# A change to a kernel

A Trainium2 kernel in raw Bass. Each change is traced through the code before it is run; then its result is given, and at the end why.

## The reference

~~~python
import numpy as np
import jax
import jax.numpy as jnp
def _softmax(x, axis=-1):
    return jax.nn.softmax(x, axis=axis)
def _gelu(x):
    return jax.nn.gelu(x, approximate=True)
def _silu(x):
    return jax.nn.silu(x)
def _sigmoid(x):
    return jax.nn.sigmoid(x)
def _layernorm(x, axis=-1, eps=1e-05):
    m = jnp.mean(x, axis=axis, keepdims=True)
    v = jnp.var(x, axis=axis, keepdims=True)
    return (x - m) / jnp.sqrt(v + eps)
def _scatter_add(tgt, idx, src, axis=0):
    return tgt.at[idx].add(src)
def _segment_sum(src, seg, n):
    return jax.ops.segment_sum(src, seg, n)
kernel_name = 'mk_adj_resnorm_d1_adj_r2_01b828'
def setup_inputs(seed: int=0):
    np.random.seed(seed)
    _w = jnp.asarray
    def _rec_inputs():
        import jax
        import jax.numpy as jnp
        _gk = jax.random.key(seed)
        x = -0.0005207 + 1.001 * jax.random.normal(jax.random.fold_in(_gk, 1), (8192, 128), jnp.float32)
        _a = jax.random.bernoulli(jax.random.fold_in(_gk, 2), 0.000488281, (8192, 8192))
        _a = jnp.logical_or(_a, jnp.eye(8192, dtype=bool))
        _af = _a.astype(jnp.float32)
        _af = _af * jax.random.uniform(jax.random.fold_in(_gk, 3), (8192, 8192), jnp.float32, 0.05, 1)
        adj = _af
        return (x, adj)
    x, adj = _rec_inputs()
    def _L0_gnn_setup():
        import jax, jax.numpy as jnp
        import numpy as np
        N, IN_C, OUT_C = (4096, 128, 128)
        key = jax.random.key(seed)
        k1, k2, k3 = jax.random.split(key, 3)
        x = jax.random.normal(k1, (N, IN_C), dtype=jnp.float32)
        adj = jax.random.uniform(k2, (N, N), dtype=jnp.float32)
        limit = float(np.sqrt(6.0 / (IN_C + OUT_C)))
        weight = jax.random.uniform(k3, (IN_C, OUT_C), dtype=jnp.float32, minval=-limit, maxval=limit)
        bias = jnp.zeros((OUT_C,), dtype=jnp.float32)
        return {'x': x, 'adj': adj, 'weight': weight, 'bias': bias}
    _L0_gnn_all = _L0_gnn_setup()
    _L0_gnn_in = {k: v for k, v in _L0_gnn_all.items() if k in ('weight', 'bias')}
    del _L0_gnn_all
    return {'x': x, 'adj': adj, 'L0_gnn_weight': _L0_gnn_in['weight'], 'L0_gnn_bias': _L0_gnn_in['bias']}
def reference(x, adj, L0_gnn_weight, L0_gnn_bias):
    import jax
    import jax.numpy as jnp
    def _L0_gnn_ref(x, adj, weight, bias):
        import jax, jax.numpy as jnp
        import numpy as np
        N, IN_C, OUT_C = (4096, 128, 128)
        deg = jnp.sum(adj, axis=1)
        d = deg ** (-0.5)
        d = jnp.where(jnp.isinf(d), 0.0, d)
        adj_norm = d[:, None] * adj * d[None, :]
        support = x @ weight
        out = adj_norm @ support + bias
        return out
    x = _layernorm(x + _L0_gnn_ref(x, adj, L0_gnn_weight, L0_gnn_bias), axis=-1)
    return x
_drawn_inputs = setup_inputs
def setup_inputs(seed=0):
    import zlib
    import numpy as np
    out = dict(_drawn_inputs(seed))
    spreads = {'L0_gnn_bias': (0.0, 0.1)}
    factors = {}
    for name, (base, spread) in spreads.items():
        noise = np.random.default_rng([zlib.crc32(name.encode()), seed]).standard_normal(out[name].shape)
        drawn = base * np.exp(spread * noise) if base else spread * noise
        out[name] = jnp.asarray(drawn.astype(out[name].dtype))
    for name, factor in factors.items():
        out[name] = (out[name] * factor).astype(out[name].dtype)
    return out
~~~

## The kernel

This version passes the check below.

~~~python
import concourse.bass as bass
from concourse import mybir
from contextlib import ExitStack
def normalized_adjacency_layernorm(nc, adj_t, x, x_t, weight, bias, out):
    f32 = mybir.dt.float32
    ALU = mybir.AluOpType
    ACT = mybir.ActivationFunctionType
    P = 128
    N, C = x.shape
    TILE = adj_t.shape[-1]
    KB = TILE // P
    NT = N // TILE
    CELLS = KB * TILE
    EPS = 1e-5
    F32_MAX = 3.4028234e38
    BAND = 3
    RING = 6
    LEAD = 4
    BANKS = 5
    PARKED = NT - 1 - BAND
    def load_order(row):
        lead = min(LEAD, row)
        only_summed = list(range(NT - 1, row + BAND, -1))
        waiting = list(range(min(row + BAND, NT - 1), row - 1, -1))
        at_once = list(range(row - 1, -1, -1))
        return only_summed + at_once[:lead] + waiting + at_once[lead:]
    def multiplied_at_once(row):
        return range(row - 1, -1, -1)
    def waited_for(col):
        return range(max(0, col - BAND), col + 1)
    def adds_through(row, position):
        return row * (NT - 1) + max(position, 1)
    band_slot = [RING + d * (d + 1) // 2 for d in range(BAND + 1)]
    SLOTS = RING + (BAND + 1) * (BAND + 2) // 2
    TURNS = NT + PARKED
    FIRST_DONE = NT - 1 - BAND
    def row_of(turn):
        return turn if turn < NT else NT + PARKED - 1 - turn
    products = []
    for i in range(NT):
        products += [(i, j) for j in multiplied_at_once(i)]
        products += [(k, i) for k in waited_for(i)]
    for t in range(NT, TURNS):
        products += [(t, j) for j in range(row_of(t) + BAND + 1, NT)]
    product_no = {p: n for n, p in enumerate(products)}
    first_of = {t: min(n for n, p in enumerate(products) if p[0] == t) for t in range(TURNS)}
    last_of = {t: max(n for n, p in enumerate(products) if p[0] == t) for t in range(TURNS)}
    loads = []
    slot_of, load_count = {}, {}
    uses, free_after = [0] * SLOTS, [(0, 0)] * SLOTS
    passing = 0
    for t in range(TURNS):
        if t == NT:
            second_ring = sorted(range(SLOTS), key=lambda s: free_after[s][1])
            passing = 0
        for pos, j in enumerate(load_order(t) if t < NT else range(row_of(t) + BAND + 1, NT)):
            if t >= NT:
                slot = second_ring[passing % SLOTS]
                passing += 1
            elif 0 <= j - t <= BAND:
                slot = band_slot[j - t] + t % (j - t + 1)
            else:
                slot = passing % RING
                passing += 1
            uses[slot] += 1
            loads.append((t, j, slot, free_after[slot]))
            slot_of[t, j], load_count[t, j] = slot, uses[slot]
            free_after[slot] = (adds_through(t, pos) if t < NT else 0,
                                product_no[t, j] + 1 if (t, j) in product_no else 0)
    with ExitStack() as ctx:
        def sb(name, shape, dt=f32):
            return ctx.enter_context(nc.sbuf_tensor(name, shape, dt))
        def ps(name, shape):
            return ctx.enter_context(nc.psum_tensor(name, shape, f32))
        def sem(name):
            return ctx.enter_context(nc.semaphore(name))
        tiles = sb("tiles", [P, SLOTS, CELLS])
        scaled = sb("scaled", [P, NT * KB, C])
        parked = sb("parked", [P, PARKED, TILE])
        sums = sb("sums", [P, 2, CELLS])
        xt_in = sb("xt_in", [P, 2, TILE])
        w_in = sb("w_in", [P, C])
        ident = sb("ident", [P, P])
        bias_in = sb("bias_in", [P, C])
        ones = sb("ones", [P, 1])
        minus_half = sb("minus_half", [P, KB])
        zeros = sb("zeros", [P, KB])
        degree = sb("degree", [P, NT, KB])
        d = sb("d", [P, NT, KB])
        is_inf = sb("is_inf", [P, KB], mybir.dt.int32)
        z_sum = sb("z_sum", [P, 2, KB])
        minus_mean = sb("minus_mean", [P, 2, KB])
        square_sum = sb("square_sum", [P, 2, KB])
        variance = sb("variance", [P, 2, KB])
        rstd = sb("rstd", [P, 2, KB])
        shift = sb("shift", [P, 2, KB])
        whole_t = sums[:, 0, 0:2 * TILE].rearrange("p (b i) -> p b i", b=2)
        z = sums[:, 0, 2 * TILE:4 * TILE].rearrange("p (b i c) -> p b i c", b=2, c=C)
        x_in = sums[:, 1, 0:2 * TILE].rearrange("p (b i c) -> p b i c", b=2, c=C)
        squares = sums[:, 1, 2 * TILE:3 * TILE].rearrange("p (i c) -> p i c", c=C)
        acc = [ps(f"acc{b}", [P, TILE]) for b in range(BANKS)]
        degree_ps = ps("degree_ps", [P, 2, KB])
        turned = [ps(f"turned{b}", [P, KB, C]) for b in range(2)]
        tile_loaded = [sem(f"tile_loaded{s}") for s in range(SLOTS)]
        xt_loaded = [sem(f"xt_loaded{b}") for b in range(2)]
        x_loaded = [sem(f"x_loaded{b}") for b in range(2)]
        y_stored = [sem(f"y_stored{b}") for b in range(2)]
        consts_loaded = sem("consts_loaded")
        consts_set = sem("consts_set")
        ident_cleared = sem("ident_cleared")
        ident_ready = sem("ident_ready")
        added = sem("added")
        multiplied = sem("multiplied")
        xw_product = sem("xw_product")
        xw_saved = sem("xw_saved")
        degree_product = sem("degree_product")
        degree_saved = sem("degree_saved")
        powered = sem("powered")
        masked = sem("masked")
        d_ready = sem("d_ready")
        scaled_ready = sem("scaled_ready")
        park_ready = sem("park_ready")
        whole_ready = sem("whole_ready")
        turned_back = sem("turned_back")
        xb_ready = sem("xb_ready")
        z_ready = sem("z_ready")
        mean_ready = sem("mean_ready")
        squared = sem("squared")
        variance_ready = sem("variance_ready")
        rstd_ready = sem("rstd_ready")
        shift_ready = sem("shift_ready")
        y_ready = sem("y_ready")
        block = ctx.enter_context(nc.Block())
        rows_of = x.rearrange("(t k p) c -> t p k c", k=KB, p=P)
        out_rows = out.rearrange("(t k p) c -> t p k c", k=KB, p=P)
        @block.sync
        def _(sp):
            sp.dma_start(w_in[:, :], weight[:, :]).then_inc(consts_loaded, 16)
            sp.dma_start(bias_in[:, :], bias.rearrange("(a c) -> a c", a=1).to_broadcast([P, C])
                         ).then_inc(consts_loaded, 16)
            for n, (t, j, slot, (adds, mults)) in enumerate(loads):
                if t < NT and (n == 0 or loads[n - 1][0] != t):
                    if t >= 2:
                        sp.wait_ge(xw_product, t - 1)
                    sp.dma_start(xt_in[:, t % 2, :], x_t[:, t * TILE:(t + 1) * TILE]
                                 ).then_inc(xt_loaded[t % 2], 16)
                if adds:
                    sp.wait_ge(added, adds)
                if mults:
                    sp.wait_ge(multiplied, mults)
                sp.dma_start(tiles[:, slot, :], adj_t[row_of(t), j]).then_inc(tile_loaded[slot], 16)
        @block.vector
        def _(dve):
            nc.vector.memset(ones[:, :], 1.0)
            nc.vector.memset(minus_half[:, :], -0.5)
            nc.vector.memset(zeros[:, :], 0.0).then_inc(consts_set, 1)
            def degree_guard(i):
                dve.wait_ge(powered, i + 1)
                nc.vector.tensor_scalar(is_inf[:, :], d[:, i, :], F32_MAX, None, ALU.is_gt
                                        ).then_inc(masked, 1)
                dve.wait_ge(masked, i + 1)
                nc.vector.copy_predicated(d[:, i, :], is_inf[:, :], zeros[:, :]).then_inc(d_ready, 1)
            for i in range(NT):
                order = load_order(i)
                for pos in range(1, NT):
                    for j in (order[0:2] if pos == 1 else order[pos:pos + 1]):
                        dve.wait_ge(tile_loaded[slot_of[i, j]], 16 * load_count[i, j])
                    total = sums[:, i % 2, :]
                    before = tiles[:, slot_of[i, order[0]], :]
                    if pos == 1:
                        if i >= 2:
                            dve.wait_ge(degree_product, i - 1)
                    else:
                        before = total
                        dve.wait_ge(added, adds_through(i, pos) - 1)
                    nc.vector.tensor_tensor(total, before, tiles[:, slot_of[i, order[pos]], :],
                                            ALU.add).then_inc(added, 1)
                    if pos == 1 and i >= 1:
                        degree_guard(i - 1)
            degree_guard(NT - 1)
            def whole(e):
                t = FIRST_DONE + e
                dve.wait_ge(multiplied, last_of[t] + 1)
                if e >= 2:
                    dve.wait_ge(turned_back, e - 1)
                if t < NT:
                    nc.vector.tensor_copy(whole_t[:, e % 2, :], acc[t % BANKS][:, :]
                                          ).then_inc(whole_ready, 1)
                else:
                    dve.wait_ge(park_ready, row_of(t) + 1)
                    nc.vector.tensor_tensor(whole_t[:, e % 2, :], acc[t % BANKS][:, :],
                                            parked[:, row_of(t), :], ALU.add).then_inc(whole_ready, 1)
            def residual(e):
                b, r = e % 2, row_of(FIRST_DONE + e)
                dve.wait_ge(x_loaded[b], 16 * (e // 2 + 1))
                if e == 0:
                    dve.wait_ge(consts_loaded, 32)
                nc.vector.tensor_tensor(x_in[:, b], x_in[:, b],
                                        bias_in[:, None, :].to_broadcast([P, KB, C]), ALU.add
                                        ).then_inc(xb_ready, 1)
                dve.wait_ge(xb_ready, e + 1)
                dve.wait_ge(turned_back, e + 1)
                if e >= 2:
                    dve.wait_ge(y_stored[b], 16 * (e // 2))
                for k in range(KB):
                    nc.vector.scalar_tensor_tensor(z[:, b, k, :], turned[b][:, k, :], d[:, r, k:k + 1],
                                                   x_in[:, b, k, :], ALU.mult, ALU.add,
                                                   accum_out=z_sum[:, b, k:k + 1]).then_inc(z_ready, 1)
                dve.wait_ge(z_ready, KB * (e + 1))
                nc.vector.tensor_scalar(minus_mean[:, b, :], z_sum[:, b, :], -1.0 / C, None, ALU.mult
                                        ).then_inc(mean_ready, 1)
            def deviation(e):
                b = e % 2
                dve.wait_ge(squared, KB * (e + 1))
                nc.vector.tensor_scalar(variance[:, b, :], square_sum[:, b, :], 1.0 / C, EPS,
                                        ALU.mult, ALU.add).then_inc(variance_ready, 1)
                dve.wait_ge(rstd_ready, e + 1)
                nc.vector.tensor_tensor(shift[:, b, :], minus_mean[:, b, :], rstd[:, b, :], ALU.mult
                                        ).then_inc(shift_ready, 1)
            whole(0)
            for e in range(NT):
                if e + 1 < NT and e < BAND:
                    whole(e + 1)
                residual(e)
                deviation(e)
                if e + 1 < NT and e >= BAND:
                    whole(e + 1)
        @block.gpsimd
        def _(pool):
            nc.gpsimd.memset(ident[:, :], 0.0).then_inc(ident_cleared, 1)
            pool.wait_ge(ident_cleared, 1)
            nc.gpsimd.affine_select(out=ident[:, :], in_=ident[:, :], compare_op=ALU.not_equal, fill=1.0,
                                    base=0, pattern=[[-1, P]], channel_multiplier=1).then_inc(ident_ready, 1)
            pool.wait_ge(consts_set, 1)
            for i in range(NT):
                pool.wait_ge(degree_saved, i + 1)
                nc.gpsimd.tensor_tensor(d[:, i, :], degree[:, i, :], minus_half[:, :], ALU.pow
                                        ).then_inc(powered, 1)
            for e in range(NT):
                pool.wait_ge(variance_ready, e + 1)
                nc.gpsimd.tensor_tensor(rstd[:, e % 2, :], variance[:, e % 2, :], minus_half[:, :], ALU.pow
                                        ).then_inc(rstd_ready, 1)
        @block.scalar
        def _(act):
            for i in range(NT):
                act.wait_ge(xw_product, i + 1)
                nc.scalar.activation(scaled[:, i * KB:(i + 1) * KB, :], turned[i % 2][:, :, :], ACT.Copy
                                     ).then_inc(xw_saved, 1)
                act.wait_ge(degree_product, i + 1)
                nc.scalar.activation(degree[:, i, :], degree_ps[:, i % 2, :], ACT.Copy).then_inc(degree_saved, 1)
                act.wait_ge(d_ready, i + 1)
                act.wait_ge(xw_saved, i + 1)
                for k in range(KB):
                    nc.scalar.activation(scaled[:, i * KB + k, :], scaled[:, i * KB + k, :], ACT.Copy,
                                         scale=d[:, i, k:k + 1]).then_inc(scaled_ready, 1)
                if BAND <= i < NT - 1:
                    act.wait_ge(multiplied, product_no[i - BAND, i] + 1)
                    nc.scalar.activation(parked[:, i - BAND, :], acc[(i - BAND) % BANKS][:, :], ACT.Copy
                                         ).then_inc(park_ready, 1)
            act.wait_ge(degree_product, NT)
            for e in range(2):
                act.dma_start(x_in[:, e], rows_of[row_of(FIRST_DONE + e)]).then_inc(x_loaded[e], 16)
            for e in range(NT):
                b, r = e % 2, row_of(FIRST_DONE + e)
                act.wait_ge(mean_ready, e + 1)
                for k in range(KB):
                    nc.scalar.activation(squares[:, k, :], z[:, b, k, :], ACT.Square,
                                         bias=minus_mean[:, b, k:k + 1],
                                         accum_out=square_sum[:, b, k:k + 1]).then_inc(squared, 1)
                if e + 2 < NT:
                    act.dma_start(x_in[:, b], rows_of[row_of(FIRST_DONE + e + 2)]).then_inc(x_loaded[b], 16)
                act.wait_ge(squared, KB * (e + 1))
                act.wait_ge(shift_ready, e + 1)
                for k in range(KB):
                    nc.scalar.activation(z[:, b, k, :], z[:, b, k, :], ACT.Identity,
                                         bias=shift[:, b, k:k + 1], scale=rstd[:, b, k:k + 1]
                                         ).then_inc(y_ready, 1)
                act.wait_ge(y_ready, KB * (e + 1))
                act.dma_start(out_rows[r], z[:, b]).then_inc(y_stored[b], 16)
            for b in range(2):
                act.wait_ge(y_stored[b], 16 * (NT // 2))
        @block.tensor
        def _(pe):
            def xw(i):
                pe.wait_ge(xt_loaded[i % 2], 16 * (i // 2 + 1))
                if i == 0:
                    pe.wait_ge(consts_loaded, 32)
                if i >= 2:
                    pe.wait_ge(xw_saved, i - 1)
                for k in range(KB):
                    last = nc.tensor.matmul(turned[i % 2][:, k, :], xt_in[:, i % 2, k * P:(k + 1) * P],
                                            w_in[:, :], start=True, stop=True)
                last.then_inc(xw_product, 1)
            def degrees(i):
                pe.wait_ge(added, (i + 1) * (NT - 1))
                if i == 0:
                    pe.wait_ge(consts_set, 1)
                if i >= 2:
                    pe.wait_ge(degree_saved, i - 1)
                for m in range(KB):
                    for k in range(KB):
                        at = k * TILE + m * P
                        last = nc.tensor.matmul(degree_ps[:, i % 2, m:m + 1], sums[:, i % 2, at:at + P],
                                                ones[:, :], start=(k == 0), stop=(k == KB - 1))
                last.then_inc(degree_product, 1)
            def multiply(t, j):
                n = product_no[t, j]
                pe.wait_ge(tile_loaded[slot_of[t, j]], 16 * load_count[t, j])
                pe.wait_ge(scaled_ready, KB * (j + 1))
                if n == first_of[t] and t >= BANKS:
                    before = t - BANKS
                    if before < FIRST_DONE:
                        pe.wait_ge(park_ready, before + 1)
                    else:
                        pe.wait_ge(whole_ready, before - FIRST_DONE + 1)
                for k in range(KB):
                    last = nc.tensor.matmul(acc[t % BANKS][:, :], scaled[:, j * KB + k, :],
                                            tiles[:, slot_of[t, j], k * TILE:(k + 1) * TILE],
                                            start=(n == first_of[t] and k == 0),
                                            stop=(n == last_of[t] and k == KB - 1))
                last.then_inc(multiplied, 1)
            def turn_back(e):
                pe.wait_ge(whole_ready, e + 1)
                if e >= 2:
                    pe.wait_ge(z_ready, KB * (e - 1))
                else:
                    pe.wait_ge(xw_saved, NT)
                if e == 0:
                    pe.wait_ge(ident_ready, 1)
                for k in range(KB):
                    last = nc.tensor.transpose(turned[e % 2][:, k, :], whole_t[:, e % 2, k * P:(k + 1) * P],
                                               ident[:, :])
                last.then_inc(turned_back, 1)
            for i in range(NT):
                xw(i)
                at_once = list(multiplied_at_once(i))
                held = 2 if i >= LEAD else 0
                for j in at_once[:len(at_once) - held]:
                    multiply(i, j)
                degrees(i)
                for j in at_once[len(at_once) - held:]:
                    multiply(i, j)
                for k in waited_for(i):
                    multiply(k, i)
                    if i == NT - 1 and k > FIRST_DONE:
                        turn_back(k - 1 - FIRST_DONE)
            for t in range(NT, TURNS):
                for m, j in enumerate(range(row_of(t) + BAND + 1, NT)):
                    multiply(t, j)
                    if m == 0:
                        turn_back(t - 1 - FIRST_DONE)
            turn_back(NT - 1)
def kernel(x, adj, L0_gnn_weight, L0_gnn_bias):
    import numpy as np
    import concourse.bacc as bacc
    from concourse import mybir
    from concourse.bass_utils import run_bass_kernel_spmd
    tile, part = 512, 128
    n, c = x.shape
    nt, kb = n // tile, tile // part
    adj = np.asarray(adj)
    x = np.ascontiguousarray(x)
    adj_t = np.ascontiguousarray(
        adj.reshape(nt, tile, nt, kb, part).transpose(0, 2, 4, 3, 1)).reshape(nt, nt, part, kb * tile)
    arrays = {
        "adj_t": adj_t, "x": x, "x_t": np.ascontiguousarray(x.T),
        "weight": np.ascontiguousarray(L0_gnn_weight), "bias": np.ascontiguousarray(L0_gnn_bias),
    }
    nc = bacc.Bacc("TRN2", target_bir_lowering=False, num_devices=1)
    aps = {name: nc.dram_tensor(name, a.shape, mybir.dt.from_np(a.dtype), kind="ExternalInput").ap()
           for name, a in arrays.items()}
    aps["adj_t"] = aps["adj_t"].rearrange("i j p (k r) -> i j p k r", k=kb)
    out = nc.dram_tensor("out", (n, c), mybir.dt.float32, kind="ExternalOutput").ap()
    normalized_adjacency_layernorm(nc, aps["adj_t"], aps["x"], aps["x_t"], aps["weight"], aps["bias"], out)
    result = run_bass_kernel_spmd(nc, [arrays], core_ids=[0])
    return result.results[0]["out"]
~~~

## The check

Each version is built for the chip and then run in the instruction-level simulator with its race detector on. The run must end, and the outputs must be finite and agree with the reference within bounds. A version can fail by a data race, a semaphore race, a deadlock, NaN or inf, wrong values, a read of memory that it has not written, or a refusal by the build. The simulator fills memory that was never written with NaN and refuses most reads of bytes that still belong to an earlier tile.

## Change 1, to the kernel above

~~~diff
--- before.py
+++ after.py
@@ -1,8 +1,9 @@
 import concourse.bass as bass
 from concourse import mybir
 from contextlib import ExitStack
-def normalized_adjacency_layernorm(nc, adj_t, x, x_t, weight, bias, out):
+def normalized_adjacency_layernorm(nc, adj_t, x, x_t, weight, bias, parked, out):
     f32 = mybir.dt.float32
+    f32r = mybir.dt.float32r
     ALU = mybir.AluOpType
     ACT = mybir.ActivationFunctionType
     P = 128
@@ -16,46 +17,58 @@
     BAND = 3
     RING = 6
     LEAD = 4
+    SPLIT_FROM = 6
+    PIECES = 4
     BANKS = 5
     PARKED = NT - 1 - BAND
+    FIRST_DONE = NT - 1 - BAND
+    TURNS = NT + PARKED
     def load_order(row):
         lead = min(LEAD, row)
         only_summed = list(range(NT - 1, row + BAND, -1))
         waiting = list(range(min(row + BAND, NT - 1), row - 1, -1))
         at_once = list(range(row - 1, -1, -1))
         return only_summed + at_once[:lead] + waiting + at_once[lead:]
-    def multiplied_at_once(row):
-        return range(row - 1, -1, -1)
+    def at_once(row):
+        return list(range(row - 1, -1, -1))
     def waited_for(col):
-        return range(max(0, col - BAND), col + 1)
+        return list(range(max(0, col - BAND), col + 1))
+    def held_back(row):
+        return 0 if row < 6 else 1 if row < 12 else 2
+    def row_of(turn):
+        return turn if turn < NT else NT + PARKED - 1 - turn
+    def second_columns(turn):
+        return list(range(row_of(turn) + BAND + 1, NT))
+    def is_split(turn, col):
+        return turn >= NT or (turn >= col - BAND and turn <= col and col >= SPLIT_FROM)
+    products = []
+    for i in range(NT):
+        products += [(i, j) for j in at_once(i)]
+        products += [(k, i) for k in waited_for(i)]
+    for t in range(NT, TURNS):
+        products += [(t, j) for j in second_columns(t)]
+    plain_no = {p: n for n, p in enumerate([p for p in products if not is_split(*p)])}
+    split_products = [p for p in products if is_split(*p)]
+    split_no = {p: n for n, p in enumerate(split_products)}
+    first_of = {t: [p for p in products if p[0] == t][0] for t in range(TURNS)}
+    last_of = {t: [p for p in products if p[0] == t][-1] for t in range(TURNS)}
+    band_slot = [RING + d * (d + 1) // 2 for d in range(BAND + 1)]
+    SLOTS = RING + (BAND + 1) * (BAND + 2) // 2
+    FACTORS = NT - 1 - BAND
+    FIRST_ONLY = -(-2 * FACTORS * KB * C // CELLS)
+    KEPT = SLOTS - FIRST_ONLY
     def adds_through(row, position):
         return row * (NT - 1) + max(position, 1)
-    band_slot = [RING + d * (d + 1) // 2 for d in range(BAND + 1)]
-    SLOTS = RING + (BAND + 1) * (BAND + 2) // 2
-    TURNS = NT + PARKED
-    FIRST_DONE = NT - 1 - BAND
-    def row_of(turn):
-        return turn if turn < NT else NT + PARKED - 1 - turn
-    products = []
-    for i in range(NT):
-        products += [(i, j) for j in multiplied_at_once(i)]
-        products += [(k, i) for k in waited_for(i)]
-    for t in range(NT, TURNS):
-        products += [(t, j) for j in range(row_of(t) + BAND + 1, NT)]
-    product_no = {p: n for n, p in enumerate(products)}
-    first_of = {t: min(n for n, p in enumerate(products) if p[0] == t) for t in range(TURNS)}
-    last_of = {t: max(n for n, p in enumerate(products) if p[0] == t) for t in range(TURNS)}
-    loads = []
-    slot_of, load_count = {}, {}
-    uses, free_after = [0] * SLOTS, [(0, 0)] * SLOTS
+    loads, slot_of, load_count = [], {}, {}
+    uses, free_after = [0] * SLOTS, [(0, 0, 0)] * SLOTS
     passing = 0
     for t in range(TURNS):
         if t == NT:
-            second_ring = sorted(range(SLOTS), key=lambda s: free_after[s][1])
+            second_ring = sorted(range(KEPT), key=lambda s: (free_after[s][2], free_after[s][1]))
             passing = 0
-        for pos, j in enumerate(load_order(t) if t < NT else range(row_of(t) + BAND + 1, NT)):
+        for pos, j in enumerate(load_order(t) if t < NT else second_columns(t)):
             if t >= NT:
-                slot = second_ring[passing % SLOTS]
+                slot = second_ring[passing % KEPT]
                 passing += 1
             elif 0 <= j - t <= BAND:
                 slot = band_slot[j - t] + t % (j - t + 1)
@@ -66,7 +79,17 @@
             loads.append((t, j, slot, free_after[slot]))
             slot_of[t, j], load_count[t, j] = slot, uses[slot]
             free_after[slot] = (adds_through(t, pos) if t < NT else 0,
-                                product_no[t, j] + 1 if (t, j) in product_no else 0)
+                                plain_no.get((t, j), -1) + 1,
+                                KB * (split_no.get((t, j), -1) + 1))
+    WHOLE, TURN_BACK, RESIDUAL, SQUARES, VARIANCE, SHIFT, STORE = 1, 2, 3, 4, 5, 6, 7
+    APART = 3
+    last_steps_from = []
+    for e in range(NT):
+        done = split_no[last_of[FIRST_DONE + e]]
+        last_steps_from.append(max(done, last_steps_from[-1] + APART) if e else done)
+    def now(step, n):
+        return [e for e in range(NT) if last_steps_from[e] + step == n]
+    ROUNDS = last_steps_from[-1] + STORE + 1
     with ExitStack() as ctx:
         def sb(name, shape, dt=f32):
             return ctx.enter_context(nc.sbuf_tensor(name, shape, dt))
@@ -74,11 +97,15 @@
             return ctx.enter_context(nc.psum_tensor(name, shape, f32))
         def sem(name):
             return ctx.enter_context(nc.semaphore(name))
-        tiles = sb("tiles", [P, SLOTS, CELLS])
+        tiles_kept = sb("tiles_kept", [P, KEPT, CELLS])
         scaled = sb("scaled", [P, NT * KB, C])
-        parked = sb("parked", [P, PARKED, TILE])
         sums = sb("sums", [P, 2, CELLS])
-        xt_in = sb("xt_in", [P, 2, TILE])
+        tile_hi = sb("tile_hi", [P, PIECES, TILE], f32r)
+        tile_lo = sb("tile_lo", [P, PIECES, TILE], f32r)
+        factor_hi = sb("factor_hi", [P, KB, C], f32r)
+        factor_lo = sb("factor_lo", [P, KB, C], f32r)
+        park_out = sb("park_out", [P, TILE])
+        xt_in = sb("xt_in", [P, TILE])
         w_in = sb("w_in", [P, C])
         ident = sb("ident", [P, P])
         bias_in = sb("bias_in", [P, C])
@@ -98,19 +125,37 @@
         z = sums[:, 0, 2 * TILE:4 * TILE].rearrange("p (b i c) -> p b i c", b=2, c=C)
         x_in = sums[:, 1, 0:2 * TILE].rearrange("p (b i c) -> p b i c", b=2, c=C)
         squares = sums[:, 1, 2 * TILE:3 * TILE].rearrange("p (i c) -> p i c", c=C)
+        park_in = sums[:, 1, 3 * TILE:4 * TILE]
+        with nc.sbuf_tensor("tiles_first", [P, FIRST_ONLY, CELLS], f32) as tiles_first:
+            pass
+        factors_hi = sb("factors_hi", [P, FACTORS * KB, C], f32r)
+        factors_lo = sb("factors_lo", [P, FACTORS * KB, C], f32r)
+        def tile(t, j):
+            slot = slot_of[t, j]
+            return tiles_kept[:, slot, :] if slot < KEPT else tiles_first[:, slot - KEPT, :]
+        def factor(buffers, t, j, k):
+            first, second = buffers
+            return second[:, (j - BAND - 1) * KB + k, :] if t >= NT else first[:, k, :]
         acc = [ps(f"acc{b}", [P, TILE]) for b in range(BANKS)]
         degree_ps = ps("degree_ps", [P, 2, KB])
         turned = [ps(f"turned{b}", [P, KB, C]) for b in range(2)]
         tile_loaded = [sem(f"tile_loaded{s}") for s in range(SLOTS)]
-        xt_loaded = [sem(f"xt_loaded{b}") for b in range(2)]
+        xt_loaded = sem("xt_loaded")
         x_loaded = [sem(f"x_loaded{b}") for b in range(2)]
         y_stored = [sem(f"y_stored{b}") for b in range(2)]
+        park_stored = sem("park_stored")
+        park_loaded = sem("park_loaded")
         consts_loaded = sem("consts_loaded")
         consts_set = sem("consts_set")
         ident_cleared = sem("ident_cleared")
         ident_ready = sem("ident_ready")
         added = sem("added")
         multiplied = sem("multiplied")
+        piece_multiplied = sem("piece_multiplied")
+        hi_ready = sem("hi_ready")
+        lo_ready = sem("lo_ready")
+        factor_hi_ready = sem("factor_hi_ready")
+        factor_lo_ready = sem("factor_lo_ready")
         xw_product = sem("xw_product")
         xw_saved = sem("xw_saved")
         degree_product = sem("degree_product")
@@ -130,25 +175,38 @@
         rstd_ready = sem("rstd_ready")
         shift_ready = sem("shift_ready")
         y_ready = sem("y_ready")
-        block = ctx.enter_context(nc.Block())
         rows_of = x.rearrange("(t k p) c -> t p k c", k=KB, p=P)
         out_rows = out.rearrange("(t k p) c -> t p k c", k=KB, p=P)
+        def wait_loaded(eng, t, j):
+            eng.wait_ge(tile_loaded[slot_of[t, j]], 16 * load_count[t, j])
+        def wait_product(eng, t, j):
+            if is_split(t, j):
+                eng.wait_ge(piece_multiplied, KB * (split_no[t, j] + 1))
+            else:
+                eng.wait_ge(multiplied, plain_no[t, j] + 1)
+        def factors_before(t, j):
+            if t < NT:
+                return j - SPLIT_FROM + 1
+            return NT - SPLIT_FROM + NT - j
+        block = ctx.enter_context(nc.Block())
         @block.sync
         def _(sp):
             sp.dma_start(w_in[:, :], weight[:, :]).then_inc(consts_loaded, 16)
             sp.dma_start(bias_in[:, :], bias.rearrange("(a c) -> a c", a=1).to_broadcast([P, C])
                          ).then_inc(consts_loaded, 16)
-            for n, (t, j, slot, (adds, mults)) in enumerate(loads):
+            for n, (t, j, slot, (adds, plain, pieces)) in enumerate(loads):
                 if t < NT and (n == 0 or loads[n - 1][0] != t):
-                    if t >= 2:
-                        sp.wait_ge(xw_product, t - 1)
-                    sp.dma_start(xt_in[:, t % 2, :], x_t[:, t * TILE:(t + 1) * TILE]
-                                 ).then_inc(xt_loaded[t % 2], 16)
+                    if t >= 1:
+                        sp.wait_ge(xw_product, t)
+                    sp.dma_start(xt_in[:, :], x_t[:, t * TILE:(t + 1) * TILE]).then_inc(xt_loaded, 16)
                 if adds:
                     sp.wait_ge(added, adds)
-                if mults:
-                    sp.wait_ge(multiplied, mults)
-                sp.dma_start(tiles[:, slot, :], adj_t[row_of(t), j]).then_inc(tile_loaded[slot], 16)
+                if plain:
+                    sp.wait_ge(multiplied, plain)
+                if pieces:
+                    sp.wait_ge(lo_ready, pieces)
+                dst = tiles_kept[:, slot, :] if slot < KEPT else tiles_first[:, slot - KEPT, :]
+                sp.dma_start(dst, adj_t[row_of(t), j]).then_inc(tile_loaded[slot], 16)
         @block.vector
         def _(dve):
             nc.vector.memset(ones[:, :], 1.0)
@@ -160,36 +218,60 @@
                                         ).then_inc(masked, 1)
                 dve.wait_ge(masked, i + 1)
                 nc.vector.copy_predicated(d[:, i, :], is_inf[:, :], zeros[:, :]).then_inc(d_ready, 1)
+            def rest_of_factor(t, j):
+                dve.wait_ge(factor_hi_ready, factors_before(t, j))
+                if t < NT and j > SPLIT_FROM:
+                    wait_product(dve, j - 1, j - 1)
+                span = slice((j - BAND - 1) * KB, (j - BAND) * KB)
+                lo = factors_lo[:, span, :] if t >= NT else factor_lo[:, :, :]
+                hi = factors_hi[:, span, :] if t >= NT else factor_hi[:, :, :]
+                nc.vector.tensor_tensor(lo, scaled[:, j * KB:(j + 1) * KB, :], hi.bitcast(f32), ALU.subtract
+                                        ).then_inc(factor_lo_ready, 1)
+            def rest_of_piece(t, j, k):
+                m = KB * split_no[t, j] + k
+                dve.wait_ge(hi_ready, m + 1)
+                wait_loaded(dve, t, j)
+                if m >= PIECES:
+                    dve.wait_ge(piece_multiplied, m - PIECES + 1)
+                nc.vector.tensor_tensor(tile_lo[:, m % PIECES, :], tile(t, j)[:, k * TILE:(k + 1) * TILE],
+                                        tile_hi[:, m % PIECES, :].bitcast(f32), ALU.subtract
+                                        ).then_inc(lo_ready, 1)
             for i in range(NT):
                 order = load_order(i)
+                waiting = ([(k, i - 1, b) for k in waited_for(i - 1) for b in range(KB)]
+                           if i > SPLIT_FROM else [])
                 for pos in range(1, NT):
                     for j in (order[0:2] if pos == 1 else order[pos:pos + 1]):
-                        dve.wait_ge(tile_loaded[slot_of[i, j]], 16 * load_count[i, j])
+                        wait_loaded(dve, i, j)
                     total = sums[:, i % 2, :]
-                    before = tiles[:, slot_of[i, order[0]], :]
+                    before = tile(i, order[0])
                     if pos == 1:
                         if i >= 2:
                             dve.wait_ge(degree_product, i - 1)
                     else:
                         before = total
                         dve.wait_ge(added, adds_through(i, pos) - 1)
-                    nc.vector.tensor_tensor(total, before, tiles[:, slot_of[i, order[pos]], :],
-                                            ALU.add).then_inc(added, 1)
+                    nc.vector.tensor_tensor(total, before, tile(i, order[pos]), ALU.add).then_inc(added, 1)
                     if pos == 1 and i >= 1:
                         degree_guard(i - 1)
+                        if waiting:
+                            rest_of_factor(i - 1, i - 1)
+                    for piece in waiting[2 * (pos - 1):2 * pos]:
+                        rest_of_piece(*piece)
             degree_guard(NT - 1)
+            rest_of_factor(NT - 1, NT - 1)
             def whole(e):
                 t = FIRST_DONE + e
-                dve.wait_ge(multiplied, last_of[t] + 1)
+                wait_product(dve, *last_of[t])
                 if e >= 2:
                     dve.wait_ge(turned_back, e - 1)
                 if t < NT:
                     nc.vector.tensor_copy(whole_t[:, e % 2, :], acc[t % BANKS][:, :]
                                           ).then_inc(whole_ready, 1)
                 else:
-                    dve.wait_ge(park_ready, row_of(t) + 1)
-                    nc.vector.tensor_tensor(whole_t[:, e % 2, :], acc[t % BANKS][:, :],
-                                            parked[:, row_of(t), :], ALU.add).then_inc(whole_ready, 1)
+                    dve.wait_ge(park_loaded, 16 * (t - NT + 1))
+                    nc.vector.tensor_tensor(whole_t[:, e % 2, :], acc[t % BANKS][:, :], park_in, ALU.add
+                                            ).then_inc(whole_ready, 1)
             def residual(e):
                 b, r = e % 2, row_of(FIRST_DONE + e)
                 dve.wait_ge(x_loaded[b], 16 * (e // 2 + 1))
@@ -214,17 +296,22 @@
                 dve.wait_ge(squared, KB * (e + 1))
                 nc.vector.tensor_scalar(variance[:, b, :], square_sum[:, b, :], 1.0 / C, EPS,
                                         ALU.mult, ALU.add).then_inc(variance_ready, 1)
+            def mean_shift(e):
+                b = e % 2
                 dve.wait_ge(rstd_ready, e + 1)
                 nc.vector.tensor_tensor(shift[:, b, :], minus_mean[:, b, :], rstd[:, b, :], ALU.mult
                                         ).then_inc(shift_ready, 1)
-            whole(0)
-            for e in range(NT):
-                if e + 1 < NT and e < BAND:
-                    whole(e + 1)
-                residual(e)
-                deviation(e)
-                if e + 1 < NT and e >= BAND:
-                    whole(e + 1)
+            for n in range(split_no[FIRST_DONE, NT - 1], ROUNDS):
+                if n < len(split_products):
+                    t, j = split_products[n]
+                    if t >= NT and (t, j) == first_of[t]:
+                        rest_of_factor(t, j)
+                    for k in range(KB):
+                        rest_of_piece(t, j, k)
+                for step, do in ((WHOLE, whole), (RESIDUAL, residual), (VARIANCE, deviation),
+                                 (SHIFT, mean_shift)):
+                    for e in now(step, n):
+                        do(e)
         @block.gpsimd
         def _(pool):
             nc.gpsimd.memset(ident[:, :], 0.0).then_inc(ident_cleared, 1)
@@ -242,6 +329,25 @@
                                         ).then_inc(rstd_ready, 1)
         @block.scalar
         def _(act):
+            def round_factor(t, j):
+                if t < NT and j > SPLIT_FROM:
+                    wait_product(act, j - 1, j - 1)
+                if t == NT:
+                    wait_product(act, NT - 1 - BAND + 1, NT - 1)
+                act.wait_ge(scaled_ready, KB * (j + 1))
+                span = slice((j - BAND - 1) * KB, (j - BAND) * KB)
+                nc.scalar.activation(factors_hi[:, span, :] if t >= NT else factor_hi[:, :, :],
+                                     scaled[:, j * KB:(j + 1) * KB, :], ACT.Copy).then_inc(factor_hi_ready, 1)
+            def round_pieces(t, j):
+                wait_loaded(act, t, j)
+                for k in range(KB):
+                    m = KB * split_no[t, j] + k
+                    if m >= PIECES:
+                        act.wait_ge(piece_multiplied, m - PIECES + 1)
+                    nc.scalar.activation(tile_hi[:, m % PIECES, :], tile(t, j)[:, k * TILE:(k + 1) * TILE],
+                                         ACT.Copy).then_inc(hi_ready, 1)
+            def load_rows(e):
+                act.dma_start(x_in[:, e % 2], rows_of[row_of(FIRST_DONE + e)]).then_inc(x_loaded[e % 2], 16)
             for i in range(NT):
                 act.wait_ge(xw_product, i + 1)
                 nc.scalar.activation(scaled[:, i * KB:(i + 1) * KB, :], turned[i % 2][:, :, :], ACT.Copy
@@ -253,22 +359,40 @@
                 for k in range(KB):
                     nc.scalar.activation(scaled[:, i * KB + k, :], scaled[:, i * KB + k, :], ACT.Copy,
                                          scale=d[:, i, k:k + 1]).then_inc(scaled_ready, 1)
-                if BAND <= i < NT - 1:
-                    act.wait_ge(multiplied, product_no[i - BAND, i] + 1)
-                    nc.scalar.activation(parked[:, i - BAND, :], acc[(i - BAND) % BANKS][:, :], ACT.Copy
-                                         ).then_inc(park_ready, 1)
+                if i >= SPLIT_FROM:
+                    round_factor(i, i)
+                if i < NT - 1:
+                    if i >= SPLIT_FROM:
+                        for k in waited_for(i):
+                            round_pieces(k, i)
+                    if i >= BAND:
+                        wait_product(act, i - BAND, i)
+                        if i > BAND:
+                            act.wait_ge(park_stored, 16 * (i - BAND))
+                        nc.scalar.activation(park_out[:, :], acc[(i - BAND) % BANKS][:, :], ACT.Copy
+                                             ).then_inc(park_ready, 1)
+                        act.wait_ge(park_ready, i - BAND + 1)
+                        act.dma_start(parked[i - BAND], park_out[:, :]).then_inc(park_stored, 16)
             act.wait_ge(degree_product, NT)
-            for e in range(2):
-                act.dma_start(x_in[:, e], rows_of[row_of(FIRST_DONE + e)]).then_inc(x_loaded[e], 16)
-            for e in range(NT):
-                b, r = e % 2, row_of(FIRST_DONE + e)
+            load_rows(0)
+            load_rows(1)
+            def load_parked(t):
+                if t == NT:
+                    act.wait_ge(park_stored, 16 * PARKED)
+                else:
+                    act.wait_ge(whole_ready, BAND + 1 + t - NT)
+                act.dma_start(park_in, parked[row_of(t)]).then_inc(park_loaded, 16)
+            def squares_of(e):
+                b = e % 2
                 act.wait_ge(mean_ready, e + 1)
                 for k in range(KB):
                     nc.scalar.activation(squares[:, k, :], z[:, b, k, :], ACT.Square,
                                          bias=minus_mean[:, b, k:k + 1],
                                          accum_out=square_sum[:, b, k:k + 1]).then_inc(squared, 1)
                 if e + 2 < NT:
-                    act.dma_start(x_in[:, b], rows_of[row_of(FIRST_DONE + e + 2)]).then_inc(x_loaded[b], 16)
+                    load_rows(e + 2)
+            def store(e):
+                b = e % 2
                 act.wait_ge(squared, KB * (e + 1))
                 act.wait_ge(shift_ready, e + 1)
                 for k in range(KB):
@@ -276,19 +400,33 @@
                                          bias=shift[:, b, k:k + 1], scale=rstd[:, b, k:k + 1]
                                          ).then_inc(y_ready, 1)
                 act.wait_ge(y_ready, KB * (e + 1))
-                act.dma_start(out_rows[r], z[:, b]).then_inc(y_stored[b], 16)
+                act.dma_start(out_rows[row_of(FIRST_DONE + e)], z[:, b]).then_inc(y_stored[b], 16)
+            load_parked(NT)
+            for n in range(split_no[FIRST_DONE, NT - 1], ROUNDS):
+                if n < len(split_products):
+                    t, j = split_products[n]
+                    if t >= NT and (t, j) == first_of[t]:
+                        round_factor(t, j)
+                    round_pieces(t, j)
+                for e in now(SQUARES, n):
+                    squares_of(e)
+                for e in now(STORE, n):
+                    store(e)
+                for e in now(WHOLE + 1, n):
+                    if BAND < e < NT - 1:
+                        load_parked(FIRST_DONE + e + 1)
             for b in range(2):
                 act.wait_ge(y_stored[b], 16 * (NT // 2))
         @block.tensor
         def _(pe):
             def xw(i):
-                pe.wait_ge(xt_loaded[i % 2], 16 * (i // 2 + 1))
+                pe.wait_ge(xt_loaded, 16 * (i + 1))
                 if i == 0:
                     pe.wait_ge(consts_loaded, 32)
                 if i >= 2:
                     pe.wait_ge(xw_saved, i - 1)
                 for k in range(KB):
-                    last = nc.tensor.matmul(turned[i % 2][:, k, :], xt_in[:, i % 2, k * P:(k + 1) * P],
+                    last = nc.tensor.matmul(turned[i % 2][:, k, :], xt_in[:, k * P:(k + 1) * P],
                                             w_in[:, :], start=True, stop=True)
                 last.then_inc(xw_product, 1)
             def degrees(i):
@@ -304,21 +442,35 @@
                                                 ones[:, :], start=(k == 0), stop=(k == KB - 1))
                 last.then_inc(degree_product, 1)
             def multiply(t, j):
-                n = product_no[t, j]
-                pe.wait_ge(tile_loaded[slot_of[t, j]], 16 * load_count[t, j])
-                pe.wait_ge(scaled_ready, KB * (j + 1))
-                if n == first_of[t] and t >= BANKS:
+                first, last = (t, j) == first_of[t], (t, j) == last_of[t]
+                if first and t >= BANKS:
                     before = t - BANKS
                     if before < FIRST_DONE:
                         pe.wait_ge(park_ready, before + 1)
                     else:
                         pe.wait_ge(whole_ready, before - FIRST_DONE + 1)
-                for k in range(KB):
-                    last = nc.tensor.matmul(acc[t % BANKS][:, :], scaled[:, j * KB + k, :],
-                                            tiles[:, slot_of[t, j], k * TILE:(k + 1) * TILE],
-                                            start=(n == first_of[t] and k == 0),
-                                            stop=(n == last_of[t] and k == KB - 1))
-                last.then_inc(multiplied, 1)
+                if is_split(t, j):
+                    multiply_split(t, j, first, last)
+                    return
+                wait_loaded(pe, t, j)
+                pe.wait_ge(scaled_ready, KB * (j + 1))
+                for k in range(KB):
+                    mm = nc.tensor.matmul(acc[t % BANKS][:, :], scaled[:, j * KB + k, :],
+                                          tile(t, j)[:, k * TILE:(k + 1) * TILE],
+                                          start=(first and k == 0), stop=(last and k == KB - 1))
+                mm.then_inc(multiplied, 1)
+            def multiply_split(t, j, first, last):
+                pe.wait_ge(factor_lo_ready, factors_before(t, j))
+                for k in range(KB):
+                    m = KB * split_no[t, j] + k
+                    hi, lo = (factor(b, t, j, k) for b in ((factor_hi, factors_hi), (factor_lo, factors_lo)))
+                    bank = acc[t % BANKS][:, :]
+                    pe.wait_ge(hi_ready, m + 1)
+                    nc.tensor.matmul(bank, lo, tile_hi[:, m % PIECES, :], start=(first and k == 0), stop=False)
+                    nc.tensor.matmul(bank, hi, tile_hi[:, m % PIECES, :], start=False, stop=False)
+                    pe.wait_ge(lo_ready, m + 1)
+                    nc.tensor.matmul(bank, hi, tile_lo[:, m % PIECES, :], start=False,
+                                     stop=(last and k == KB - 1)).then_inc(piece_multiplied, 1)
             def turn_back(e):
                 pe.wait_ge(whole_ready, e + 1)
                 if e >= 2:
@@ -333,23 +485,20 @@
                 last.then_inc(turned_back, 1)
             for i in range(NT):
                 xw(i)
-                at_once = list(multiplied_at_once(i))
-                held = 2 if i >= LEAD else 0
-                for j in at_once[:len(at_once) - held]:
+                early = len(at_once(i)) - held_back(i)
+                for j in at_once(i)[:early]:
                     multiply(i, j)
                 degrees(i)
-                for j in at_once[len(at_once) - held:]:
+                for j in at_once(i)[early:]:
                     multiply(i, j)
-                for k in waited_for(i):
-                    multiply(k, i)
-                    if i == NT - 1 and k > FIRST_DONE:
-                        turn_back(k - 1 - FIRST_DONE)
-            for t in range(NT, TURNS):
-                for m, j in enumerate(range(row_of(t) + BAND + 1, NT)):
-                    multiply(t, j)
-                    if m == 0:
-                        turn_back(t - 1 - FIRST_DONE)
-            turn_back(NT - 1)
+                if i < NT - 1:
+                    for k in waited_for(i):
+                        multiply(k, i)
+            for n in range(split_no[FIRST_DONE, NT - 1], ROUNDS):
+                if n < len(split_products):
+                    multiply(*split_products[n])
+                for e in now(TURN_BACK, n):
+                    turn_back(e)
 def kernel(x, adj, L0_gnn_weight, L0_gnn_bias):
     import numpy as np
     import concourse.bacc as bacc
@@ -370,7 +519,8 @@
     aps = {name: nc.dram_tensor(name, a.shape, mybir.dt.from_np(a.dtype), kind="ExternalInput").ap()
            for name, a in arrays.items()}
     aps["adj_t"] = aps["adj_t"].rearrange("i j p (k r) -> i j p k r", k=kb)
+    parked = nc.dram_tensor("parked", (nt, part, tile), mybir.dt.float32, kind="Internal").ap()
     out = nc.dram_tensor("out", (n, c), mybir.dt.float32, kind="ExternalOutput").ap()
-    normalized_adjacency_layernorm(nc, aps["adj_t"], aps["x"], aps["x_t"], aps["weight"], aps["bias"], out)
+    normalized_adjacency_layernorm(nc, aps["adj_t"], aps["x"], aps["x_t"], aps["weight"], aps["bias"], parked, out)
     result = run_bass_kernel_spmd(nc, [arrays], core_ids=[0])
     return result.results[0]["out"]
~~~

### Trace

**Step 1. Inventory, in the diff's order.**
- Signature: a DRAM scratch `parked` is added, and `f32r` is named.
- Constants: `SPLIT_FROM` = 6 and `PIECES` = 4. `held_back` replaces `held`.
- Numbering: `products` divides into `plain_no` and `split_no`. `free_after` becomes a triple (adds, plain, pieces).
- Slots: `KEPT` stay for both passes, and `FIRST_ONLY` overlay the factor buffers. `second_ring` covers only `KEPT`.
- Schedule: `last_steps_from`, `now` and `ROUNDS` are new.
- SBUF: `tile_hi`/`tile_lo`, `factor_hi`/`factor_lo`, `factors_hi`/`factors_lo`, `park_out`, a single `xt_in`, and `park_in` inside `sums`.
- Semaphores: `piece_multiplied`, `hi_ready`, `lo_ready`, `factor_hi_ready`, `factor_lo_ready`, `park_stored`, `park_loaded`, and one `xt_loaded`.
- SP: waits on `lo_ready` before reloading a slot whose tile was split.
- DVE: remainders are interleaved with the adds of the next row, and the tail becomes rounds.
- ACT: rounds factors and pieces, and parks through DRAM.
- PE: `multiply_split` does three matmuls per piece.
- Host: an internal DRAM tensor.

**Step 2. Sizes.** N = 8192, so NT = 16, KB = 4, CELLS = 2048, PARKED = 12, FIRST_DONE = 12, TURNS = 28. SLOTS = 6 + 10 = 16. FACTORS = 12, FIRST_ONLY = 12288/2048 = 6, KEPT = 10. The overlay holds 6·8192 = 49152 bytes, and the two factor arrays hold 2·48·128·4 = 49152 bytes, which is the same span. The total per partition is 81920 + 32768 + 16384 + 16384 + 4096 + 4096 + 1536 + about 756 + 49152, or roughly 207100 bytes, against about 208 KiB usable. Space fits.

**Step 3. Numbering.** Split products are four per column: column 6 has 0..3, column 7 has 4..7, column 10 has 16..19 and column 15 has 36..39. Turn 16 has (16,15) = 40, and turn 27 ends at 117. `factors_before` gives 1 for column 6, 10 for column 15, then 11 for (16,15) and 22 for (27,4). ACT and DVE each make ten factor calls and then twelve, in that order. These counts agree.

**Step 4. Is the four-deep piece ring safe?** ACT writes `tile_hi[m % 4]` after `piece_multiplied >= m - 3`, and DVE does the same for `tile_lo`. That increment sits on the third matmul of the piece. The Trainium skill's TensorE page says matmuls complete in program order, so it covers the first two as well. DVE reads `tile_hi` after `hi_ready >= m + 1`. PE waits for both. All matmul operands of a split piece are f32r. This ring closes.

**Step 5. Factor and tile lifetimes.** `factor_hi` is rewritten after `wait_product(act, j - 1, j - 1)`, the last user of the previous column's factor, and DVE takes the same wait for `factor_lo`. A split tile is read by ACT and by DVE. The reload waits only for `lo_ready`, but each remainder itself waited for `hi_ready`, so both readers are finished. There is no race here. The question remaining is whether that wait can always be met, because the signalling engine also waits for loads.

**Step 6. Who raises `lo_ready`, and when?** In row i > 6, DVE holds sixteen pieces of column i-1 in the order k = i-4, i-3, i-2, i-1. After the add at position pos it runs `waiting[2 * (pos - 1):2 * pos]`. The four pieces of the diagonal product (i-1,i-1) are entries 12..15, so they run after the adds at positions 7 and 8. Before each add, DVE executes `wait_loaded` for `order[pos]`.

The diagonal tile always uses `band_slot[0] + t % 1` = slot 6. Therefore (i,i) replaces (i-1,i-1), and its load waits for `lo_ready >= 4 * (split_no[i-1,i-1] + 1)`, all sixteen pieces of the column.

**Step 7. First trip, row 7.** `load_order(7)` is 15..11 (five), then 6,5,4,3, then 10,9,8,7. The diagonal is at index 5 + 4 + 3 = 12. The pieces of column 6 finish after position 8, before DVE needs position 12. It is satisfiable: SP waits for `lo_ready >= 16`, and DVE reaches 16 using earlier tiles.

**Step 8. A middle trip, row 10.** The order is 15,14 | 9,8,7,6 | 13,12,11,10. The diagonal is at index 9. After position 8, `lo_ready` is 64, which (10,10) needs because `split_no[9,9]` = 15. It is just satisfied.

**Step 9. Row 11.** `only_summed` is range(15, 14, -1) = [15]. The order is 15 | 10,9,8,7 | 14,13,12,11 | 6..0. Index 8 is column 11, the diagonal. `split_no[10,10]` is 19, so SP holds the load of (11,11) at `sp.wait_ge(lo_ready, 80)`. Rows 7..10 of DVE gave 64. In row 11, positions 1..7 give fourteen more, for 78. At position 8 DVE first executes `wait_loaded(dve, 11, 11)`. The last two pieces, m = 78 and 79, come after that wait in the same in-order stream.

Could another engine raise `lo_ready`? Its only increment is in `rest_of_piece`, called only by DVE. Could the tile be loaded by an earlier load count? The wait asks for 16 · `load_count[11,11]`, and slot 6 has been loaded once per row, so the twelfth load is required; only eleven have been issued. SP waits for DVE and DVE waits for SP.

**Step 10. The other band tiles in row 11.** (11,14) at index 5 replaces (7,10), whose pieces run by position 2. (11,13) at index 6 replaces (8,10), done by position 4. (11,12) at index 7 replaces (9,10), done by position 6. Only the diagonal crosses. Row 12, with its diagonal at index 7, would have the same crossing, but it is never reached.

**Step 11. Remaining places.** `xt_in` is single, and its reload waits for `xw_product >= t`. `park_out` is rewritten after `park_stored >= 16 * (i - BAND)`, and its DMA is issued after `park_ready`. `factors_hi` is first written after (13,15) has been multiplied, far beyond row 11. Whether the builder accepts a handle whose context has closed, as `tiles_first` is used, is not shown by the printed lines.

**Step 12. Weighing.** Up to row 10 every new access is ordered by a semaphore, and no earlier fault was found. The cycle in row 11 depends only on program order and counts, so it would hold on every schedule: SP stops at `lo_ready >= 80`, with 78 reached, and DVE stops on the twelfth load of slot 6. PE, ACT and GpSimd would then starve. The forecast is a deadlock.

Verdict before the run: it deadlocks (chance of passing: 4 in 100).

### Result

The version deadlocked.

~~~text
DeadlockException: Deadlock detected!
simulate(): machine quiescent with 27 timeline(s) still parked — deadlock:
  core 0 I-1807: parked on SemWait { wait: SyncWait { sync_type: semaphore, id: 106, ant_name: Some("tile_loaded6"), wait_mode: sem_ge_imm, wait_value: Some(192), wait_reg: None }, receive_overhead_ns: 11 }
  core 0 I-3977: parked on SemWait { wait: SyncWait { sync_type: semaphore, id: 137, ant_name: Some("degree_saved"), wait_mode: sem_ge_imm, wait_value: Some(12), wait_reg: None }, receive_overhead_ns: 35 }
  core 0 I-4360: parked on SemWait { wait: SyncWait { sync_type: semaphore, id: 134, ant_name: Some("xw_product"), wait_mode: sem_ge_imm, wait_value: Some(12), wait_reg: None }, receive_overhead_ns: 8 }
[cut]
~~~

## Trying a fix

Step 9 found it: the first line's tile_loaded6 at 192 = 16 · 12, slot 6's twelfth load; its own lines give degree_saved 12 and xw_product 12 (message cut). Rows 12 to 15 cross likewise; row 15 needs sixteen pieces before position 4, so six per position.

~~~diff
--- before.py
+++ after.py
@@ -257,5 +257,5 @@
                         if waiting:
                             rest_of_factor(i - 1, i - 1)
-                    for piece in waiting[2 * (pos - 1):2 * pos]:
+                    for piece in waiting[6 * (pos - 1):6 * pos]:
                         rest_of_piece(*piece)
             degree_guard(NT - 1)
~~~

All sixteen remainders now follow positions 1 to 3, and no split band tile of rows 7 to 15 is awaited before position 4. In row 15 that also precedes the load of column 8, which needs product (15,14). The remainders need only loads of earlier rows, so no new cycle is expected. Space and counts stay. The risk is the second pass, which has not run yet: its rounds, overlay and split rounding could hide another fault. Chance of passing: 80 in 100.

The patched version passed the check.

The run confirms that the fixed pace clears rows 11 to 15 and that the second pass, the slot overlay and the split rounding agree with the reference; the patched version was not run on a chip. It cures the fault. It gives up part of the spread: the remainders lie behind three adds instead of eight, also in rows 7 to 10. The six is tied to row 15's order, so another `LEAD` or `BAND` needs a recount.

## Why change 1 failed

Each stream is in order, so an increment that stands behind a wait cannot help to satisfy it. That follows from the code; the Trainium skill's page on hangs lists unsatisfiable semaphore waits as a cause, so a chip would hang too (not run). The first kernel had no such cycle: its reloads waited on `added` and `multiplied`, not on split pieces interleaved with DVE's adds.

The trace in hindsight. The forecast was right, and by the real cause. Step 9 decided it. SP's wait on `lo_ready` is not among the printed lines; that half of the cycle is read from the code. Recounting confirms steps 7, 8 and 10: row 7 has its diagonal at index 12, row 10 at index 9 with 64 reached, and in row 11 the other three band tiles clear in time. Step 10 names only the diagonal for row 12; there (12,13) at index 6 already crosses, with 10 of the 12 pieces it needs. Step 5 says that the reload waits only for `lo_ready`; for a tile of the first pass SP also waits on `added`, so the add's read is covered too.

Step 11 left open whether the builder accepts `tiles_first` after its context closed. The run reached the simulator, so the build did accept it, and the patched version keeps it. The trace named no second fault, and none showed once the cycle was gone.

To carry over. When a buffer reload is made to wait, directly or through another engine, for work interleaved into the same in-order stream that later waits for that reload, compare, for each row, the position where the last needed piece is issued with the position of the load wait. Check the rows where the awaited tile stands earlier in the order, not only the first one.
